# A change to a kernel

A Trainium2 kernel in raw Bass. Each change is traced through the code before it is run; then its result is given, and at the end why.

## The inputs

From the reference program:

~~~python
kernel_name = 'mk_decoder_postln_d1_seqx_r2_754a04'
~~~

The reference program's inputs, by name, type and shape:

~~~text
x: float32 [4, 2048, 512]
ctx_1024: float32 [4, 154, 512]
fside_1x16xSxS2_0: float32 [1, 16, 2048, 154]
L0_attn_Wq: float32 [512, 512]
L0_attn_Wk: float32 [512, 512]
L0_attn_fc1_w: float32 [16, 1]
L0_attn_fc1_b: float32 [16]
L0_attn_fc2_w: float32 [512, 16]
L0_attn_fc2_b: float32 [512]
L0_xattn_w_out: float32 [512, 512]
L0_ffn_W_in: float32 [512, 2048]
L0_ffn_b_in: float32 [2048]
L0_ffn_W_out: float32 [2048, 512]
L0_ffn_b_out: float32 [512]
~~~

## The kernel

This version passes the check below. Parts that the changes do not touch are left out, as marked.

~~~python
import numpy as np
import concourse.bass as bass
from concourse import mybir
from collections import namedtuple
from contextlib import ExitStack
F32 = mybir.dt.float32
F16 = mybir.dt.float16
BF16 = mybir.dt.bfloat16
ALU = mybir.AluOpType
ACT = mybir.ActivationFunctionType
AX = mybir.AxisListType
RMAX = bass.bass_isa.ReduceOp.max
P = 128
BATCH, SEQ, DIM = 4, 2048, 512
# ... lines 15 to 28 left out
SelfAttentionDone = namedtuple("SelfAttentionDone", "x1_out ks_out kb_out proj_done raw_ready rope_ready exp_done "
                               "hT_ready y_ready scores_ready a_ready blocks jobs pieces last")
def self_attention_stage(nc, x_rows, x_cols, wq_cols, wk_cols, fc1_w, fc1_b, fc2_stack, fc2_select,
                         rope_cos, rope_sin, causal_bias, identity, key_stack, key_blocks, ks_dram, kb_dram, x1_rows, bias_rows, b_rows, rows_in,
# ... lines 33 to 41 left out
    with ExitStack() as ctx:
# ... lines 43 to 95 left out
        x1_out = [sem(f"x1_out{i}") for i in range(2)]
# ... lines 97 to 138 left out
        def at(b, j, off):
            return b + (j + off) // BLOCKS, (j + off) % BLOCKS
        def inside(b, j):
            return not isinstance(b, int) or 0 <= b * BLOCKS + j < NBLOCKS
# ... lines 143 to 157 left out
        def _(sp):
# ... lines 159 to 162 left out
            def step(b, j):
                if inside(*at(b, j, 2)) and not (isinstance(b, int) and b < 0):
                    nb, nj = at(b, j, 2)
                    sp.wait_ge(x_lo_ready, b * BLOCKS + j + 1)
                    sp.dma_start(xc[:, nj % 2], x_cols[bass.ds(nb, 1), :, nj * BLK:(nj + 1) * BLK].rearrange(
                        "b (c p) t -> p (b c) t", p=P)).then_inc(xc_in[nj % 2], 16)
                if inside(b, j):
# ... lines 170 to 172 left out
                    sp.dma_start(xr[:, j % 2], x_row_blocks[bass.ds(n, 1)].rearrange(
# ... lines 174 to 177 left out
        def _(pool):
# ... lines 179 to 188 left out
            def root_and_store(b, j):
# ... lines 190 to 195 left out
                pool.dma_start(x1_rows[bass.ds(b, 1), j * BLK:(j + 1) * BLK, :].rearrange("b (t p) d -> p (b t) d", p=P),
                               x1[:, j % 2]).then_inc(x1_out[j % 2], 16)
            def load_keys(b, j):
                if not inside(b, j):
                    return
                pool.dma_start(ks_stage[:], key_stack[bass.ds(b, 1), :, j * 4 * KPAD:(j + 1) * 4 * KPAD].rearrange(
                    "b r k -> r (b k)")).then_inc(keys_in, 16)
                pool.dma_start(kb_stage[:], key_blocks[bass.ds(b, 1), :, j * 4 * KEYS:(j + 1) * 4 * KEYS].rearrange(
                    "b r k -> r (b k)")).then_inc(keys_in, 16)
            def split_keys(b, j):
# ... lines 206 to 219 left out
                pool.dma_start(ks_dram[bass.ds(b, 1), :, j * 4 * KPAD:(j + 1) * 4 * KPAD].rearrange(
                    "b r k -> r (b k)"), ks16[:]).then_inc(ks_out, 16)
                pool.dma_start(kb_dram[bass.ds(b, 1), :, j * 4 * KEYS:(j + 1) * 4 * KEYS].rearrange(
# ... lines 223 to 319 left out
        def _(dve):
# ... lines 321 to 436 left out
            def normalise(b, j):
# ... lines 438 to 444 left out
                if counts(16 * (b * 2 + j // 2)):
                    dve.wait_ge(x1_out[j % 2], 16 * (b * 2 + j // 2))
# ... lines 447 to 566 left out
    return SelfAttentionDone(x1_out=x1_out, ks_out=ks_out, kb_out=kb_out, proj_done=proj_done, raw_ready=raw_ready,
# ... lines 568 to 573 left out
def cross_attention_stage(nc, x1_rows, ks_dram, kb_dram, v_main, v_tail, bias_rows, bias_main, bias_tail,
                          w_out, identity, x2_rows, rows_in, block, done, sems, shared):
# ... lines 576 to 579 left out
    with ExitStack() as ctx:
# ... lines 581 to 590 left out
        x1t = sb("x1t", [P, 2, DIM], F32)
        stack = sb("stack", [P, 3, HEADS, P], F16)
        q16 = sb("q16", [P, 2, DIM], F16)
        q_heads = sb("q_heads", [P, 2, DIM], F16)
# ... lines 595 to 601 left out
        bn = misc[:, 11:23].rearrange("p (e k) -> p e k", e=2)
        rsum = misc[:, 23:39].rearrange("p (c t h) -> p c t h", c=2, t=2)
        vm = sb("vm", [P, 2, HEADS, VW], F32)
        vt = sb("vt", [P, 2, GROUPS, 4 * VW], F32)
        bt_tail = sb("bt_tail", [P, GROUPS, BLK], F32)
        logit = sb("logit", [P, 4, BLK], F32)
        pT = sb("pT", [P, 2, 5, BLK], F32)
        comb = sb("comb", [P, 2, 2, P], F32)
        comb_hi = sb("comb_hi", [P, 2, 2, P], F16)
        comb_lo = sb("comb_lo", [P, 2, 2, P], F16)
        combT = sb("combT", [P, 2, 2, KC, BLK], F16)
        xres = sb("xres", [P, 2, DIM], F32)
        y = sb("y2", [P, 2, DIM], F32)
        x2t = sb("x2t", [P, 2, DIM], F32)
        amax_t = sb("amax_t", [P, 4 * UNITS], F32)
        ps_m = [ctx.enter_context(nc.psum_tensor(f"ps_m{i}", [P, 512], F32)) for i in range(2)]
        ps_l = [ctx.enter_context(nc.psum_tensor(f"ps_l{i}", [P, 512], F32)) for i in range(2)]
        ps_o = [ctx.enter_context(nc.psum_tensor(f"ps_o{i}", [P, 512], F32)) for i in range(2)]
        ps_w = ctx.enter_context(nc.psum_tensor("ps_w", [P, 512], F32))
        ps_t = ctx.enter_context(nc.psum_tensor("ps_t", [P, 512], F32))
        ps_t16 = ps_t[:, :].bitcast(F16)
        x2_out = pair("x2_out")
        consts_in = sem("consts_in2")
        wo_in = sem("wo_in")
        half_set = sem("half_set")
        ident_ready = sem("ident_ready")
        x1_in = pair("x1_in")
        xres_in = pair("xres_in")
        kb_in = pair("kbt_in")
        ks_in = pair("kst_in")
        v_in = pair("v_in")
        bt_in = [sem(f"bt_in{g}") for g in range(GROUPS)]
        q16_ready = sem("q16_ready")
        high_ready = sem("q_high_ready")
        low_ready = sem("q_low_ready")
        qT_in = pair("qT_in")
        mx_done = sem("mx_done")
        mx_ready = sem("mx_ready")
        st_in = [sem(f"st_in{i}") for i in range(3)]
        lg_done = sem("lg_done")
        biased = sem("biased")
        exp_done = sem("exp_done2")
        pv_done = sem("pv_done")
        rsum_ready = sem("rsum_ready")
        comb_ready = sem("comb_ready")
        comb_high = sem("comb_high")
        comb_split = sem("comb_split")
        wo_ready = sem("wo_ready")
        ct_done = sem("ct_done")
        ct_ready = sem("ct_ready")
        w_done = sem("w_done")
        y_ready = sem("y_ready2")
        bn_ready = sem("bn_ready")
        mv_ready = sem("mv_ready")
        vare_ready = sem("vare_ready")
        rstd_ready = sem("rstd_ready2")
        x2_ready = sem("x2_ready")
        amax_part = sem("amax_part")
        QUARTERS = 4 * UNITS
        TAIL = QUARTERS - 4
        def at(n, i, off):
            return n + (i + off) // 4, (i + off) % 4
        def inside(n, i):
            return not isinstance(n, int) or 0 <= 4 * n + i < QUARTERS
        LEAD = -8
        def over_quarters(lo, hi, quarter):
            for q in range(lo, hi):
                quarter(q // 4, q % 4, (q // 4) % 2)
        def over_spans(lo, hi, quarter):
            for q in range(lo, hi):
                quarter(q // 16, q // 4 % 4, q % 4)
        def span_at(s, b, i, off):
            k = 4 * b + i + off
            return s + k // 16, k // 4 % 4, k % 4
        def stack_turned(eng, tile):
            eng.wait_ge(st_in[tile % 3], 16 * (tile // 3 + 1))
        def first(n):
            return isinstance(n, int) and n == 0
        def last(n):
            return isinstance(n, int) and n == UNITS - 1
# ... lines 682 to 696 stand in the diff
                    return
                tile = 4 * n + t
                sp.wait_ge(mx_ready, 8 * (tile + 1))
                sp.wait_ge(high_ready, tile + 1)
                sp.wait_ge(low_ready, tile + 1)
                if n >= 2:
                    sp.wait_ge(lg_done, 20 * (n - 1))
                sp.dma_start_transpose(qs[:, n % 2, :, t * P:(t + 1) * P],
                                       stack[:, tile % 3].rearrange("p h d -> p (h d)")).then_inc(st_in[tile % 3], 16)
            def load_x1(s, b, t):
                if not inside(4 * s + b, t):
                    return
                tile = 4 * (4 * s + b) + t
                sp.wait_ge(done.x1_out[s % 2], 16 * (2 * b + s // 2 + 1))
                if not (isinstance(s, int) and tile < 2):
                    sp.wait_ge(high_ready, tile - 1)
                    sp.wait_ge(low_ready, tile - 1)
                sp.dma_start(x1t[:, t % 2], x1_rows[b].rearrange("(s t p) d -> s t p d", t=4, p=P)[
                    bass.ds(s, 1), t].rearrange("s p d -> p (s d)")).then_inc(x1_in[t % 2], 16)
            def load_residual(s, b, t):
                if not inside(4 * s + b, t):
                    return
                tile = 4 * (4 * s + b) + t
                if not (isinstance(s, int) and tile < 2):
                    sp.wait_ge(y_ready, tile - 1)
                sp.dma_start(xres[:, t % 2], x1_rows[b].rearrange("(n p) d -> n p d", p=P)[
                    bass.ds(4 * s + t, 1)].rearrange("n p d -> p (n d)")).then_inc(xres_in[t % 2], 16)
            def load_bias(s, g):
                sp.dma_start(bt_main[:, g], bias_main[4 * g:4 * g + 4].rearrange("h k (s t) -> k h s t", t=BLK)[
                    :, :, bass.ds(s, 1), :].rearrange("k h s t -> k h (s t)")).then_inc(bt_in[g], 16)
                sp.dma_start(bt_tail[:, g], bias_tail[g].rearrange("k (s t) -> k s t", t=BLK)[
                    :, bass.ds(s, 1), :].rearrange("k s t -> k (s t)")).then_inc(bt_in[g], 16)
            def load_kb(b, e):
                sp.dma_start(kb[:, e], kb_dram[b]).then_inc(kb_in[e], 16)
            def load_ks(b, e):
                rows = ks_dram[b].rearrange("r (h k) -> r h k", h=HEADS)
                sp.dma_start(ks[0:3 * HD, e], rows[0:3 * HD]).then_inc(ks_in[e], 16)
                sp.dma_start(ks[3 * HD:STACK, e], rows[3 * HD:STACK]).then_inc(ks_in[e], 16)
            def load_v(b, e):
                sp.dma_start(vm[:, e], v_main[b]).then_inc(v_in[e], 16)
                sp.dma_start(vt[:, e], v_tail[b]).then_inc(v_in[e], 16)
            sp.wait_ge(done.proj_done, done.jobs)
            sp.wait_ge(done.rope_ready, 2 * done.blocks)
            sp.dma_start(ident_f[:], identity).then_inc(consts_in, 16)
            load_x1(0, 0, 0)
            sp.wait_ge(done.kb_out, 16 * BLOCKS)
            load_kb(0, 0)
            load_x1(0, 0, 1)
            sp.wait_ge(done.ks_out, 16 * BLOCKS)
            load_ks(0, 0)
            def quarter(s, b, i):
# ... lines 748 to 754 stand in the diff
                if 4 * n + i == -3:
                    for j in range(2):
                        sp.wait_ge(done.x1_out[j], 16 * done.blocks // 2)
                    sp.wait_ge(done.ks_out, 16 * done.blocks)
                    sp.wait_ge(done.kb_out, 16 * done.blocks)
                    load_bias(0, 0)
                if 4 * n + i == -2:
                    load_v(0, 0)
                    load_bias(0, 1)
                    load_kb(1, 1)
                if n < 0:
                    return
                load_residual(*span_at(s, b, i, -6))
                if isinstance(s, int) and n == 0 and i < 2:
                    load_bias(0, 2 + i)
                if isinstance(s, int) and n == 0 and i == 2:
                    w_chunks = w_out.rearrange("(c p) n -> p c n", p=P)
                    sp.dma_start(y[:], w_chunks[:, 0:2]).then_inc(wo_in, 16)
                    sp.dma_start(x2t[:], w_chunks[:, 2:4]).then_inc(wo_in, 16)
                if isinstance(s, int) and n >= UNITS:
                    return
                if i == 0 and not (isinstance(s, int) and n >= UNITS - 2):
                    sp.wait_ge(mx_done, 32 * (n + 1))
                    load_kb((b + 2) % BATCH, b % 2)
                if i == 1 and not last(n):
                    if not first(n):
                        sp.wait_ge(pv_done, 8 * n)
                    load_ks((b + 1) % BATCH, (b + 1) % 2)
                    load_v((b + 1) % BATCH, (b + 1) % 2)
                if not (isinstance(s, int) and s == UNITS // BATCH - 1) and b == BATCH - 1 and i >= 1:
                    sp.wait_ge(biased, 5 * (4 * n + i))
                    load_bias(s + 1, i - 1)
                if not first(n) and b == 0 and i == 0:
                    sp.wait_ge(biased, 20 * n)
                    load_bias(s, GROUPS - 1)
            for q in range(-8, TAIL):
                quarter(q // 16, q // 4 % 4, q % 4)
            rest["sp"] = lambda q: quarter(q // 16, q // 4 % 4, q % 4)
        @block.gpsimd
        def _(pool):
            pool.wait_ge(done.rope_ready, 2 * done.blocks)
            pool.memset(minus_half[:], -0.5).then_inc(half_set, 1)
            def load_rows(s, t):
                pool.dma_start(b_rows[:, t], bias_rows.rearrange("h (s t p) k -> t p h s k", t=4, p=P)[
                    t, :, :, bass.ds(s, 1), :].rearrange("p h s k -> p h (s k)")).then_inc(rows_in[t], 16)
            def low_half(s, b, t):
                if not inside(4 * s + b, t):
                    return
                tile = 4 * (4 * s + b) + t
                pool.wait_ge(q16_ready, tile + 1)
                if tile >= 3:
                    stack_turned(pool, tile - 3)
                pool.tensor_tensor(stack[:, tile % 3, :, 2 * HD:3 * HD],
                                   x1t[:, t % 2].rearrange("p (h d) -> p h d", d=HD),
                                   q16[:, t % 2].rearrange("p (h d) -> p h d", d=HD), ALU.subtract).then_inc(low_ready, 1)
            def combined_low(s, b, g):
                if not inside(4 * s + b, g):
                    return
                group = 4 * (4 * s + b) + g
                pool.wait_ge(comb_high, group + 1)
                if not (isinstance(group, int) and group == 0):
                    pool.wait_ge(ct_done, group)
                pool.tensor_tensor(comb_lo[:], comb[:], comb_hi[:], ALU.subtract).then_inc(comb_split, 1)
            def reciprocal_root(s, b, t):
                if not inside(4 * s + b, t):
                    return
                tile = 4 * (4 * s + b) + t
                pool.wait_ge(vare_ready, tile + 1)
                pool.tensor_tensor(rstd[:, t % 2:t % 2 + 1], vare[:, t % 2:t % 2 + 1], minus_half[:],
                                   ALU.pow).then_inc(rstd_ready, 1)
            def finish(s, b, t):
                if not inside(4 * s + b, t):
                    return
                tile = 4 * (4 * s + b) + t
                e = t % 2
                pool.wait_ge(rstd_ready, tile + 1)
                if not (isinstance(tile, int) and tile < 2):
                    pool.wait_ge(x2_out[e], 16 * (2 * (4 * s + b) + t // 2))
                    pool.wait_ge(amax_part, tile - 1)
                pool.tensor_tensor(spacer[:], minus_half[:], minus_half[:], ALU.mult)
                pool.tensor_scalar(x2t[:, e], y[:, e], mv[:, e, 0:1], rstd[:, e:e + 1],
                                   ALU.subtract, ALU.mult).then_inc(x2_ready, 1)
                pool.wait_ge(x2_ready, tile + 1)
                pool.dma_start(x2_rows[b].rearrange("(s t p) d -> s t p d", t=4, p=P)[
                    bass.ds(s, 1), t].rearrange("s p d -> p (s d)"), x2t[:, e]).then_inc(x2_out[e], 16)
            pool.wait_ge(half_set, 1)
            def quarter(s, b, i):
                n = 4 * s + b
                combined_low(*span_at(s, b, i, -2))
                reciprocal_root(*span_at(s, b, i, -7))
                finish(*span_at(s, b, i, -7))
                low_half(*span_at(s, b, i, 6))
                if isinstance(s, int) and not 0 <= n < 4 * (UNITS // BATCH - 1):
                    pass
                elif b == 2:
                    pool.wait_ge(mx_done, 8 * (4 * (n + 1) + i + 1))
                    load_rows(s + 1, i)
            over_spans(LEAD, -5, quarter)
            done.last["split_keys"]()
            over_spans(-5, -4, quarter)
            done.last["load_rows"]()
            done.last["root_and_store"]()
            over_spans(-4, TAIL, quarter)
            rest["pool"] = lambda q: quarter(q // 16, q // 4 % 4, q % 4)
        @block.scalar
        def _(act):
            def token_half(nu, t):
                if not inside(nu, t):
                    return
                tile = 4 * nu + t
                act.wait_ge(x1_in[t % 2], 16 * (2 * nu + t // 2 + 1))
                if not (isinstance(tile, int) and tile < 2):
# ... lines 867 to 872 stand in the diff
                tile = 4 * nu + t
                if tile >= 3:
                    stack_turned(act, tile - 3)
                x = x1t[:, t % 2].rearrange("p (h d) -> p h d", d=HD)
                act.activation(stack[:, tile % 3, :, 0:HD], x, ACT.Copy)
                act.activation(stack[:, tile % 3, :, HD:2 * HD], x, ACT.Copy).then_inc(high_ready, 1)
            def weights(n, g, k):
                if not inside(n, g):
                    return
                group = 4 * n + g
                act.wait_ge(biased, 5 * group + k + 1)
                if k == 0 and not (isinstance(group, int) and group < 2):
                    act.wait_ge(pv_done, 2 * (group - 1))
                act.activation(pT[:, g % 2, k, :], logit[:, (g + k) % 4], ACT.Exp, scale=SCALE).then_inc(exp_done, 1)
            def combined_high(nu, g):
                if not inside(nu, g):
                    return
                group = 4 * nu + g
                act.wait_ge(comb_ready, 2 * group + 2)
                if not (isinstance(group, int) and group == 0):
                    act.wait_ge(ct_done, group)
                act.activation(comb_hi[:], comb[:], ACT.Copy).then_inc(comb_high, 1)
            def copy_combined(nu, g, eu):
                if not inside(nu, g):
                    return
                act.wait_ge(ct_done, 4 * nu + g + 1)
                if not (isinstance(nu, int) and nu < 2):
                    act.wait_ge(w_done, 4 * (nu - 1))
# ... lines 901 to 906 stand in the diff
                weights(n, i, 2)
                combined_high(*at(n, i, -2))
                weights(n, i, 3)
                stack_halves(*at(n, i, 6))
                weights(n, i, 4)
                token_half(*at(n, i, 7))
            over_quarters(LEAD, -5, quarter)
            done.last["exps"]()
            done.last["attn_relu"]()
            over_quarters(-5, -4, quarter)
            for t in range(4):
                done.last["squares"](t)
            over_quarters(-4, TAIL, quarter)
            rest["act"] = lambda q: quarter(q // 4, q % 4, (q // 4) % 2)
        @block.vector
        def _(dve):
            def maximum(nu, t, k):
                if not inside(nu, t):
                    return
                tile = 4 * nu + t
                dve.wait_ge(mx_done, 8 * tile + k + 1)
                if k == 0 and tile >= 3:
                    stack_turned(dve, tile - 3)
                dve.tensor_reduce(stack[:, tile % 3, 2 * k:2 * k + 2, 3 * HD], ps_m[k % 2][:, 0:2 * KEYS].rearrange(
                    "p (h k) -> p h k", h=2), AX.X, ALU.max, negate=True).then_inc(mx_ready, 1)
            def add_bias(n, g, k):
                if not inside(n, g):
                    return
                at = 20 * n + 5 * g + k
                dve.wait_ge(lg_done, at + 1)
                if first(n) and g == 0 and k == 0:
                    for j in range(2):
                        dve.wait_ge(done.x1_out[j], 16 * done.blocks // 2)
                    dve.wait_ge(done.ks_out, 16 * done.blocks)
                    dve.wait_ge(done.kb_out, 16 * done.blocks)
                if k == 0:
                    dve.wait_ge(bt_in[g], 32 * (n // 4 + 1))
                if not (isinstance(at, int) and at < 4):
                    dve.wait_ge(exp_done, at - 3)
                bias = bt_tail[:, g] if k == 0 else bt_main[:, g, k - 1]
                dve.tensor_tensor(logit[:, (g + k) % 4], ps_l[(5 * g + k) % 2][:], bias, ALU.add).then_inc(biased, 1)
            def normalise(nu, g, c):
                if not inside(nu, g):
                    return
                at = 2 * (4 * nu + g) + c
                o = ps_o[c][:, 0:8 * VW].rearrange("p (a w) -> p a w", w=VW)
                dve.wait_ge(pv_done, at + 1)
                if not (isinstance(at, int) and at < 2):
                    dve.wait_ge(comb_ready, at - 1)
                dve.reciprocal(rsum[:, c].rearrange("p t h -> p (t h)"), o[:, :, HD]).then_inc(rsum_ready, 1)
                dve.wait_ge(rsum_ready, at + 1)
                if not (isinstance(at, int) and at < 2):
                    dve.wait_ge(comb_split, 4 * nu + g)
                dve.tensor_tensor(comb[:, c].rearrange("p t (h d) -> p (t h) d", d=HD), o[:, :, 0:HD],
                                  rsum[:, c].rearrange("p t h -> p (t h)")[:, :, None].to_broadcast([P, 8, HD]),
                                  ALU.mult).then_inc(comb_ready, 1)
            def residual(nu, t):
                if not inside(nu, t):
                    return
                tile = 4 * nu + t
                s = t % 2
                dve.wait_ge(w_done, tile + 1)
                dve.wait_ge(xres_in[s], 16 * (2 * nu + t // 2 + 1))
                if not (isinstance(tile, int) and tile < 2):
                    dve.wait_ge(x2_ready, tile - 1)
                dve.scalar_tensor_tensor(out=y[:, s], in0=ps_w[:], scalar=1.0 / WSCALE, in1=xres[:, s],
                                         op0=ALU.mult, op1=ALU.add).then_inc(y_ready, 1)
                dve.wait_ge(y_ready, tile + 1)
                dve.bn_stats(bn[:, s], y[:, s]).then_inc(bn_ready, 1)
                dve.wait_ge(bn_ready, tile + 1)
                dve.memset(bn_spacer[:], 0.0)
                dve.bn_aggr(mv[:, s], bn[:, s]).then_inc(mv_ready, 1)
                dve.wait_ge(mv_ready, tile + 1)
                if not (isinstance(tile, int) and tile < 2):
                    dve.wait_ge(rstd_ready, tile - 1)
                dve.tensor_scalar(vare[:, s:s + 1], mv[:, s, 1:2], EPS, None, ALU.add).then_inc(vare_ready, 1)
            dve.wait_ge(consts_in, 16)
            dve.tensor_copy(ident_h[:], ident_f[:]).then_inc(ident_ready, 1)
            dve.memset(stack[:, :, :, STACK:P], 0.0).then_inc(ident_ready, 1)
            def magnitude(nu, t):
# ... lines 987 to 1022 left out
            done.last["first_layer"]()
            over_quarters(LEAD, -4, quarter)
            done.last["residual"]()
            over_quarters(-4, -3, quarter)
            done.last["variance"]()
            done.last["normalise"]()
# ... lines 1029 to 1032 left out
        def _(pe):
            def max_pair(nu, t, eu, k):
# ... lines 1035 to 1037 left out
                if k == 0:
                    pe.wait_ge(qT_in[t % 2], 16 * (2 * nu + t // 2 + 1))
# ... lines 1040 to 1044 left out
                pe.matmul(out, q_heads[:, t % 2, (k // 2) * P:(k // 2 + 1) * P],
                          kb[:, eu, 2 * k * KEYS:(2 * k + 2) * KEYS], start=True, stop=False)
                pe.matmul(out, ident_h[:], b_rows[:, t, 2 * k:2 * k + 2, :],
                          start=False, stop=True).then_inc(mx_done, 1)
            def logits(n, e, g, k):
# ... lines 1050 to 1052 left out
                if first(n) and g == 0 and k == 0:
                    pe.wait_ge(done.exp_done, done.pieces)
                    pe.wait_ge(done.y_ready, 4 * done.blocks)
                    pe.wait_ge(done.hT_ready, done.blocks)
# ... lines 1057 to 1121 left out
            pe.wait_ge(done.raw_ready, done.jobs)
# ... lines 1123 to 1135 left out
            done.last["transpose_pre"]()
            over_quarters(LEAD, -4, quarter)
            for t in range(4):
                done.last["second_layer"](t)
# ... lines 1140 to 1143 left out
def feed_forward_stage(nc, x2_rows, w_in_rows, b_in, w_out_rows, b_out, hidden, resid, out, block, sems, shared, tail):
# ... lines 1145 to 1151 left out
    with ExitStack() as outer:
# ... lines 1153 to 1161 left out
        with ExitStack() as ctx:
# ... lines 1163 to 1263 left out
            def _(pool):
# ... lines 1265 to 1280 left out
                def store_blk(n):
                    pool.wait_ge(xres_ready, n + 1)
                    pool.dma_start(resid[bass.ds(n, 1)].rearrange("n p t d -> p (n t) d"), xres[:]).then_inc(xres_out, 16)
                    for g in range(FG):
                        pool.wait_ge(h_ready, 16 * n + 4 * g + 4)
                        pool.dma_start(hidden[bass.ds(n, 1), g].rearrange("n p c t -> p (n c) t"),
# ... lines 1287 to 1477 left out
        with ExitStack() as ctx:
# ... lines 1479 to 1517 left out
            def _(sp):
                def load_group(n, g):
                    if not (isinstance(n, int) and n == 0):
                        sp.wait_ge(shifted, 4 * n + g - 3)
                    src = hidden[n:n + 1] if isinstance(n, int) else hidden[bass.ds(n, 1)]
                    sp.dma_start(hT[:, g], src[:, g].rearrange("n p c t -> p (n c) t")).then_inc(hT_in[g], 16)
                def load_row(n, t):
                    if not (isinstance(n, int) and n == 0 and t < 2):
                        sp.wait_ge(y_ready, 4 * n + t - 1)
                    src = resid[n:n + 1] if isinstance(n, int) else resid[bass.ds(n, 1)]
# ... lines 1528 to 1541 left out
            def _(pool):
# ... lines 1543 to 1548 left out
                def store(n, t):
                    dst = out_blocks[n:n + 1] if isinstance(n, int) else out_blocks[bass.ds(n, 1)]
# ... lines 1551 to 1689 left out
def build(nc, x_rows, x_cols, wq_cols, wk_cols, fc1_w, fc1_b, fc2_stack, fc2_select, rope_cos, rope_sin, causal_bias,
          identity, key_stack, key_blocks, v_main, v_tail, bias_rows, bias_main, bias_tail, w_out,
          w_in_rows, b_in, w_out_rows, b_out, out):
    x1_rows = nc.dram_tensor("x1_rows", (BATCH, SEQ, DIM), F32).ap()
# ... lines 1694 to 1698 left out
    with nc.Block() as block, ExitStack() as sems:
# ... lines 1700 to 1703 left out
        done = self_attention_stage(nc, x_rows, x_cols, wq_cols, wk_cols, fc1_w, fc1_b, fc2_stack, fc2_select, rope_cos,
                                    rope_sin, causal_bias, identity, key_stack, key_blocks, ks_dram, kb_dram, x1_rows,
# ... lines 1706 to 1714 left out
        tail = cross_attention_stage(nc, x1_rows, ks_dram, kb_dram, v_main, v_tail, bias_rows, bias_main, bias_tail, w_out,
                                     identity, x2_rows, rows_in, block, done, sems, shared)
# ... lines 1717 to 1784 left out
~~~

## The check

Each version is built for the chip and then run in the instruction-level simulator with its race detector on. The run must end, and the outputs must be finite and agree with the reference within bounds. A version can fail by a data race, a semaphore race, a deadlock, NaN or inf, wrong values, a read of memory that it has not written, or a refusal by the build. The simulator fills memory that was never written with NaN and refuses most reads of bytes that still belong to an earlier tile.

## Change 1, to the kernel above

~~~diff
--- before.py
+++ after.py
@@ -682,15 +682,6 @@
         rest = {}
         @block.sync
         def _(sp):
-            def turn_heads(s, b, t):
-                if not inside(4 * s + b, t):
-                    return
-                tile = 4 * (4 * s + b) + t
-                sp.wait_ge(q16_ready, tile + 1)
-                if tile >= 2:
-                    sp.wait_ge(mx_done, 8 * (tile - 1))
-                sp.dma_start_transpose(q_heads[:, t % 2].rearrange("p (c r) -> p c r", r=P),
-                                       q16[:, t % 2]).then_inc(qT_in[t % 2], 16)
             def turn_stack(s, b, t):
                 n = 4 * s + b
                 if not inside(n, t):
@@ -748,7 +739,6 @@
                 n = 4 * s + b
                 if 4 * n + i == -7:
                     sp.wait_ge(ident_ready, 2)
-                turn_heads(*span_at(s, b, i, 6))
                 turn_stack(*span_at(s, b, i, 4))
                 if 4 * n + i >= -5:
                     load_x1(*span_at(s, b, i, 7))
@@ -867,6 +857,15 @@
                     act.wait_ge(qT_in[t % 2], 16 * (2 * nu + t // 2))
                     act.wait_ge(low_ready, tile - 1)
                 act.activation(q16[:, t % 2], x1t[:, t % 2], ACT.Copy).then_inc(q16_ready, 1)
+            def turn_heads(nu, t):
+                if not inside(nu, t):
+                    return
+                tile = 4 * nu + t
+                act.wait_ge(q16_ready, tile + 1)
+                if tile >= 2:
+                    act.wait_ge(mx_done, 8 * (tile - 1))
+                act.dma_start_transpose(q_heads[:, t % 2].rearrange("p (c r) -> p c r", r=P),
+                                        q16[:, t % 2]).then_inc(qT_in[t % 2], 16)
             def stack_halves(nu, t):
                 if not inside(nu, t):
                     return
@@ -901,6 +900,7 @@
                 act.activation(combT[:, eu, :, g, :], ps_t16.rearrange("p (a t) -> p a t", a=2),
                                ACT.Copy).then_inc(ct_ready, 1)
             def quarter(n, i, e):
+                turn_heads(*at(n, i, 6))
                 copy_combined(*at(n, i, -3), (e + (i - 3) // 4) % 2)
                 weights(n, i, 0)
                 weights(n, i, 1)
~~~

### Trace

1. Hunks in order.
   - Hunk 1 removes SP's `turn_heads`: a transposing DMA from `q16[:, t % 2]` to `q_heads[:, t % 2]`, with waits on `q16_ready` and `mx_done` and an increment of `qT_in[t % 2]` by 16.
   - Hunk 2 removes its call at offset 6 in SP's `quarter`. The call stood after the `ident_ready` wait of quarter -7 and before `turn_stack(... 4)`.
   - Hunk 3 defines the same routine on ACT, with `(nu, t)` in place of `(s, b, t)`.
   - Hunk 4 calls it first in ACT's `quarter(n, i, e)` with `at(n, i, 6)`.

2. Names and shapes. On SP, `tile = 4 * (4 * s + b) + t`; on ACT, `tile = 4 * nu + t`. `over_quarters` passes `q // 4, q % 4`.
   - q=-8: `at(-2, 0, 6)` gives (-1, 2), so `inside` is false and nothing is issued.
   - q=-6: `at(-2, 2, 6)` gives (0, 0), tile 0.
   - q=9: `at(2, 1, 6)` gives (3, 3), tile 15.
   The tile sequence equals the old one. Near the end, tile QUARTERS-1 falls at q=QUARTERS-7, inside the loop that runs to TAIL=QUARTERS-4, and later calls return at `inside`.

3. Legality. The Trainium skill's DMA page allows plain DMA transpose from SP or ACT, with a 2-byte dtype and an SBUF destination. `q16` and `q_heads` are F16 with 128 partitions. The operands are unchanged, so the move creates no illegal operand.

4. Is `q16` complete when ACT issues the DMA? `token_half` for tile T runs at the end of quarter T-7 and ends in `.then_inc(q16_ready, 1)`. `turn_heads` for T is the first call of quarter T-6 and has `act.wait_ge(q16_ready, tile + 1)`. For tile 0 the wait is for 1, and for tile 9 it is for 10. Every producer precedes its wait on ACT, so the wait cannot block ACT on its own later instruction.

5. Is the `q16` slot overwritten while the DMA reads it? `token_half` for tile 2 waits `qT_in[0]` at 16*(0+1)=16, which is tile 0's full completion. For tile 7, slot 1, it waits 16*(2+1)=48, which covers tiles 1, 3 and 5. ACT issued tile 5's transpose at q=-1, before `token_half` for tile 7 at q=0. The full multiple of 16 is required, so partial engine completions do not pass it.

6. Is `q_heads` overwritten under PE? For tile 2, `act.wait_ge(mx_done, 8)` covers tile 0's eight pairs. For tile 9 it waits for 64, which covers tiles 0 to 7. The matching read waits `qT_in[t % 2]` at `16 * (2 * nu + t // 2 + 1)`. Both directions of this slot stay closed.

7. Does each `qT_in` semaphore mix two DMAs in flight? Tile T+2 on the same semaphore is issued only after `mx_done` covers tile T. PE reached those pairs only after T's `qT_in` count was full. ACT is now the only issuer, and with these two waits no count is shared with another in-flight transfer.

8. Which ordering did SP supply besides the two explicit waits? SP waited for `proj_done`, `rope_ready`, `kb_out`, `ks_out` at 16*BLOCKS and, at q=-7, `ident_ready` 2.
   - `proj_done` and `rope_ready` precede `load_x1(0, 0, 0)`. Its `x1_in` completion gates `token_half(0)`, then `q16_ready`, so these two still reach ACT.
   - SP's wait for `kb_out` precedes the load of tile 1, not that of tile 0. SP's own waits for `ks_out` and `ident_ready` no longer precede the transpose of tile 0.
   `ident_ready` also proves the `stack` padding memset is done, and `turn_stack` reads that padding. It stays behind the retained SP wait. Whether `q_heads` reuses bytes that Vector or Pool still read at that point depends on left-out allocations, so no fault can be claimed.

9. Can the new ACT wait close a cycle in the prologue? At q=-6 and q=-5 tiles 0 and 1 need no `mx_done`. `done.last["exps"]()` and `done.last["attn_relu"]()` run before q=-5, and `squares` runs before q=-4. Tile 2 at q=-4 waits `mx_done` 8. All of ACT's listed stage-one work therefore precedes the first such wait. Pool's `load_rows`, which can gate the max pairs, stands before its own `root_and_store`, so ACT's q=-4 work is not visibly ahead of it.

10. Steady state: at q, ACT waits for the pairs of tile q+4 before `weights` of group q. PE's `quarter` is left out, so its offset for the pairs is not visible. If the pairs of q+4 lie in PE quarter q-1, they depend on earlier weights only. If they lie in quarter q, logits have slack: `logit` has four slots, so with 5q exponentials done, `biased` can reach 5q+4. The two `ps_l` banks let logits run through k=4 as well. `add_bias` k=4 then waits for exp 5q+1, which ACT would be holding. A cycle needs the remaining maxima or PE's pairs to sit behind that or behind group q's PV, and the printed lines do not show this.

11. SP side of the same cycle: with the transpose gone, SP at q goes straight to `turn_stack` for q+4. It waits `mx_ready` 8(q+5), `high_ready` and `low_ready` q+5. ACT produced that `high_ready` at q-2, so ACT's new position does not withhold it. `load_x1` for q+7 still carries its waits `high_ready, tile - 1` and `low_ready, tile - 1`.

12. Are two transposing streams now in flight together? SP issues `turn_stack` into `qs`, and ACT issues `turn_heads` into `q_heads`. For tile q+4, SP waits `mx_ready` 8(q+5), and ACT for tile q+6 waits `mx_done` 8(q+5). Nearly the same event releases both, and neither waits for the other's full count. The Trainium skill's DMA page says that crossbar transposes from SP and ACT in flight together silently corrupt both destinations on the chip. This is a real hardware hazard. It is not an overlap of bytes: sources `q16` and `stack` and destinations `q_heads` and `qs` are distinct. The skill does not say that a simulator models this corruption.

13. Weighing. Every byte-level dependency of the moved DMA keeps a full-count semaphore wait, and no cycle follows from the printed lines. The riskiest access is ACT's write of `q_heads`, closed by `act.wait_ge(mx_done, 8 * (tile - 1))`. The unserialised transposes are the main risk, unsafe on silicon. If the check models that hazard, a race report is the likeliest failure, with the unseen PE order a lesser risk. The forecast is a narrow pass in the simulator.

Verdict before the run: it passes the check (chance of passing: 57 in 100).

### Result

The version failed with a data race.

~~~text
RaceCondition: Serialization hazard (transpose DMA then transpose DMA): the earlier instruction completes at semaphore $173 >= 16 and engine SP has only waited for $173 >= 0 when the current instruction issues; two descriptor streams (different issuing engines or SWDGE queues) may have crossbar transposes in flight at the same time. On trn2 both complete with status ok while whole source rows can land in the wrong columns of both destinations. Make that engine wait for the value the earlier instruction completes at, its full completion count: a smaller count, or waiting only until the earlier instruction has issued, is not enough.
Earlier instruction:
I-7268 : ACT DmaTransposeAnt wait:S[q16_ready]>=2 out=[dt.float16@q_heads_set+512:[[1024, 128], [128, 4], [1, 128]]] in=[dt.float16@q16_set+512:[[1024, 128], [1, 512]]] tile_src_rows=16 tile_src_cols=128  update:S[qT_in1]+=16
Current instruction:
I-5542 :  SP DmaTransposeAnt wait:S[q_low_ready]>=1 out=[dt.float16@qs_set:[[16384, 128], [512, 16], [1, 128]]] in=[dt.float16@stack_set:[[6144, 128], [1, 2048]]] tile_src_rows=16 tile_src_cols=128  update:S[st_in0]+=16
~~~

## Trying a fix

Step 12 found this fault. The earlier DMA is ACT's tile 1 `turn_heads` (`q16_ready` 2, `qT_in1`, $173 at 16); the current one is SP's tile 0 `turn_stack`, updating `st_in0`. Both engines need full-count waits, ordering heads u+2, stack u, heads u+3.

~~~diff
--- before.py
+++ after.py
@@ -689,4 +689,7 @@
                 tile = 4 * n + t
                 sp.wait_ge(mx_ready, 8 * (tile + 1))
+                for ahead in (1, 2):
+                    if inside(n, t + ahead):
+                        sp.wait_ge(qT_in[(t + ahead) % 2], 16 * ((tile + ahead) // 2 + 1))
                 sp.wait_ge(high_ready, tile + 1)
                 sp.wait_ge(low_ready, tile + 1)
@@ -865,4 +868,6 @@
                 if tile >= 2:
                     act.wait_ge(mx_done, 8 * (tile - 1))
+                if tile >= 3:
+                    stack_turned(act, tile - 3)
                 act.dma_start_transpose(q_heads[:, t % 2].rearrange("p (c r) -> p c r", r=P),
                                         q16[:, t % 2]).then_inc(qT_in[t % 2], 16)
~~~

Stack u waits for heads u+1 and u+2; heads T waits for stack T-3, so the streams alternate with full counts. Tile 0's waits are `qT_in[1]` 16 and `qT_in[0]` 32. Later increments follow the counted ones or the wait. The last two stack tiles need no new heads completion. The main risk is a deadlock through left-out PE order: ACT waits ahead of its weights. Pairs likely run one quarter after their heads, which leaves no cycle. Chance of passing: 74 in 100.

The patched version passed the check.

The pass confirms full-count waits in both directions; the patched version was not run on a chip. It cures the fault and keeps `turn_heads` on ACT, giving up the overlap of the two transposing streams. From tile 1 on, the `ahead` = 1 wait repeats the one for `ahead` = 2 of the previous tile. The forecast's "Pairs likely run one quarter after their heads" guessed at left-out PE lines. No run tested either hunk alone.

## Why change 1 failed

The deciding rule is the one in the Trainium skill's DMA page: a later stream's transpose must wait for the earlier stream's full completion count. Disjoint buffers do not help. Before the change both transposes were issued from SP, so they formed one stream. A chip is exposed too: the skill reports silently wrong columns in both destinations, measured on trn2. This kernel was not run there.

The trace in hindsight. Step 12 found the fault, calling it "a real hardware hazard", then left open whether the simulator models it. Step 13 turned that into "a narrow pass". It did allow for a race report "if the check models that hazard", but gave that case too little weight, although the check runs a race detector. Its "Every byte-level dependency of the moved DMA keeps a full-count semaphore wait" went beyond step 8, which had left the reuse of bytes by `q_heads` open; the check of the patched version reported no race there.

The pair that step 12 compared, `turn_stack` of tile q+4 and ACT's tile q+6, is exposed too. The report names the pair with ACT's tile q+5, issued a quarter earlier: at q=-4 these are stack tile 0 and heads tile 1.

Step 10 feared a cycle through ACT's `mx_done` wait. The patched version keeps that wait ahead of `weights` and ran to the end, so in this check no such cycle closed. Step 10's claim that two `ps_l` banks let logits run through k=4 rests on PE waits that are not printed.

To carry over. When a DMA transpose moves to another issuing engine, list every transpose on the other descriptor streams, gathers with transpose issued from GpSimd included. Wherever two could be in flight together, the later must be ordered, directly or through other waits, after the earlier one's full completion count, whichever stream comes first and even where no bytes overlap. This check reports such an order when it is missing, so a missing one should be forecast as a failure.
